# A change to a kernel

A Trainium2 kernel in raw Bass. Each change is traced through the code before it is run; then its result is given, and at the end why.

## The inputs

From the reference program:

~~~python
kernel_name = 'mk_perceiver_d2_seqx_r4_0c5ecc'
~~~

The reference program's inputs, by name, type and shape:

~~~text
x: float32 [16, 64, 256]
ctx_768: float32 [16, 1601, 192]
L0_xattn_wq: float32 [256, 256]
L0_xattn_bq: float32 [256]
L0_xattn_wk: float32 [192, 256]
L0_xattn_bk: float32 [256]
L0_xattn_wv: float32 [192, 256]
L0_xattn_bv: float32 [256]
L0_xattn_wo: float32 [256, 256]
L0_xattn_bo: float32 [256]
L0_attn_norm_w: float32 [256]
L0_attn_Wq: float32 [256, 1024]
L0_attn_Wkv: float32 [256, 1024]
L0_attn_Wout: float32 [512, 256]
L0_attn_q_gamma: float32 [16, 64]
L0_attn_k_gamma: float32 [8, 64]
L0_ffn_w1: float32 [256, 1024]
L0_ffn_b1: float32 [1024]
L0_ffn_w2: float32 [1024, 256]
L0_ffn_b2: float32 [256]
L1_xattn_Wq: float32 [256, 512]
L1_xattn_Wk: float32 [192, 512]
L1_xattn_Wv: float32 [192, 512]
L1_xattn_Wo: float32 [512, 256]
L1_xattn_bo: float32 [256]
L1_attn_t_k: float32 [256, 256]
L1_attn_t_v: float32 [256, 256]
L1_attn_t_q: float32 [256, 256]
L1_attn_W1: float32 [64, 256]
L1_attn_b1: float32 [64]
L1_attn_W2: float32 [256, 64]
L1_attn_b2: float32 [256]
L1_ffn_ln_gamma: float32 [256]
L1_ffn_ln_beta: float32 [256]
L1_ffn_router_w: float32 [8, 256]
L1_ffn_gate_up_w: float32 [8, 1536, 256]
L1_ffn_down_w: float32 [8, 256, 768]
L1_ffn_shared_gate_up_w: float32 [512, 256]
L1_ffn_shared_down_w: float32 [256, 256]
~~~

## The kernel

This version passes the check below. Parts that the changes do not touch are left out, as marked.

~~~python
from contextlib import ExitStack
import concourse.bass as bass
from concourse import mybir
F32 = mybir.dt.float32
F32R = mybir.dt.float32r
I32 = mybir.dt.int32
U32 = mybir.dt.uint32
ALU = mybir.AluOpType
ACT = mybir.ActivationFunctionType
AX = mybir.AxisListType
NB, NQ, D, DC, NK = 16, 64, 256, 192, 1601
NT = 8
KT = 13
NS = 23
KL = NK - 12 * 128
# ... lines 16 to 18 left out
    def at(self, event=None, by=1):
        self.n += by
        if event is not None:
            self.value[event] = self.n
        return self.h
    def __call__(self, event):
        return self.h, (self.value[event] if self.counted else 0)
    def now(self):
        return self.h, self.n
class Counted:
    def then_inc(self, sem, by):
        return self
class Counting:
    def wait_ge(self, sem, value):
        return None
# ... lines 34 to 43 left out
    def wait_ge(self, sem, value):
        if value > 0 and self.met.get(id(sem), 0) < value:
            self.met[id(sem)] = value
            self.e.wait_ge(sem, value)
# ... lines 48 to 62 left out
def flat(v):
    return v.rearrange("p a b -> p (a b)")
def mm(e, out, pairs, first=True, last=True):
    n = len(pairs)
    for i, (a, b) in enumerate(pairs):
        m = e.matmul(out, a, b, start=(first and i == 0), stop=(last and i == n - 1))
    return m
class Chip:
    def __init__(self, nc, d, out, ctx):
        self.nc, self.d, self.out, self.ctx, self.signals = nc, d, out, ctx, []
        self.ps = ctx.enter_context(nc.psum_tensor("ps", [128, 8, 512], F32))
# ... lines 74 to 76 left out
        self.hT = self.sb("hT", [128, 2, NT * 128])
        self.ident = self.sb("ident", [128, 128])
        self.small = self.sb("small", [128, 512])
        self.biasb, self.zeros = self.sb("biasb", [128, 256]), self.sb("zeros", [128, 256])
        cc = Carve(self.small)
        self.par, self.parq, self.mask1, self.fold = cc(128, 2), cc(128, 2), cc(128, 2), cc(128, 64)
        self.bq, self.bkc, self.bvc = cc(128, 2), cc(128, 2), cc(128, 2)
        self.eord = cc(128, 8)
        self.normw, self.qg, self.kg, self.b1c = cc(128, 2), cc(128, 8), cc(128, 8), cc(128, 8)
        self.tb1, self.tb2 = cc(128, 1)[0:64], cc(128, 2)
# ... lines 87 to 92 stand in the diff
        self.ys_d = nc.dram_tensor("sum_rows", (128 * 9, D), F32, kind="Internal").ap()
        self.in_x, self.in_const, self.in_wkv, self.in_wqo = self.sig("in_x"), self.sig("in_const"), self.sig("in_wkv"), self.sig("in_wqo")
        self.in_ctx, self.in_bias, self.zeroed = self.sig("in_ctx"), [self.sig(f"in_bias{i}") for i in range(3)], self.sig("zeroed")
        self.in_sa, self.in_ff, self.in_x1 = self.sig("in_sa"), self.sig("in_ff"), self.sig("in_x1")
        self.dv, self.ac, self.po = self.sig("dve_own"), self.sig("act_own"), self.sig("pool_own")
        self.var, self.root, self.normed = self.sig("var"), self.sig("root"), self.sig("normed")
        self.hT_turned, self.hT_act, self.hT_dve = self.sig("hT_turned"), self.sig("hT_act"), self.sig("hT_dve")
        self.biased, self.x_new = self.sig("biased"), self.sig("x_new")
        self.w_hi, self.w_lo = self.sig("w_hi"), self.sig("w_lo")
        self.split_hi, self.split_lo = self.sig("split_hi"), self.sig("split_lo")
        self.scored, self.maxed = self.sig("scored"), self.sig("maxed")
        self.exp_a, self.exp_b = self.sig("exp_a"), self.sig("exp_b")
        self.p_turned, self.p_hi, self.p_lo = self.sig("p_turned"), self.sig("p_hi"), self.sig("p_lo")
        self.summed, self.o_out, self.o_norm, self.o_turned = self.sig("summed"), self.sig("o_out"), self.sig("o_norm"), self.sig("o_turned")
        self.projected, self.a_out = self.sig("projected"), self.sig("a_out")
        self.q_made, self.q_hi, self.q_out, self.q_diag = self.sig("q_made"), self.sig("q_hi"), self.sig("q_out"), self.sig("q_diag")
    def sb(self, name, shape, dt=F32):
        return self.ctx.enter_context(self.nc.sbuf_tensor(name, shape, dt))
    def sig(self, name):
        self.signals.append(Signal(self.ctx.enter_context(self.nc.semaphore("s_" + name))))
        return self.signals[-1]
    def turn(self, e, out, v, k=128):
        return e.transpose(out, v, self.ident[0:k, 0:k])
def moments(c, e, w, tag, t):
# ... lines 117 to 122 stand in the diff
    w.wait_ge(*c.root(tag))
    e.reciprocal(c.rs, c.sd).then_inc(c.dv.at(), 1)
    if rms:
        w.wait_ge(*c.dv.now())
        e.tensor_tensor(c.ss2, c.rs, c.rs, ALU.mult).then_inc(c.dv.at(), 1)
        w.wait_ge(*c.dv.now())
        e.tensor_tensor(c.ss2, c.ss2, c.mv[:, :, 1], ALU.mult).then_inc(c.dv.at(), 1)
        w.wait_ge(*c.dv.now())
        e.tensor_scalar(c.ve, c.ss2, 1.1920929e-07, None, ALU.add).then_inc(c.var.at((tag, "rms")), 1)
        w.wait_ge(*c.root((tag, "rms")))
        e.reciprocal(c.ss2, c.sd).then_inc(c.dv.at(), 1)
        w.wait_ge(*c.dv.now())
        e.tensor_tensor(c.rs, c.rs, c.ss2, ALU.mult).then_inc(c.dv.at(), 1)
    w.wait_ge(*c.dv.now())
    for t in range(NT):
        e.tensor_scalar(c.h[:, t, :], c.x[:, t, :], c.mv[:, t, 0:1], c.rs[:, t:t + 1],
                        ALU.subtract, ALU.mult).then_inc(c.normed.at((tag, t)), 1)
def norm_act(c, e, w, tag, rms=False):
    w.wait_ge(*c.var(tag))
    e.activation(c.sd, c.ve, ACT.Sqrt).then_inc(c.root.at(tag), 1)
    if rms:
        w.wait_ge(*c.var((tag, "rms")))
        e.activation(c.sd, c.ve, ACT.Sqrt).then_inc(c.root.at((tag, "rms")), 1)
def turn_h_pe(c, e, w, tag, taken):
    n = 0
    for half in range(2):
# ... lines 149 to 157 left out
def take_h_act(c, e, w, tag):
    for n in range(4):
        half, k = n // 2, n % 2
        w.wait_ge(*c.hT_turned((tag, n)))
        e.copy(c.hT[:, k, 512 * half:512 * half + 512], c.ps[:, n % 2, :]).then_inc(c.hT_act.at((tag, n)), 1)
def latents(c, first):
    nc, d, ps, hT = c.nc, c.d, c.ps, c.hT
    arena0, arenaR0 = first
    ar, arr = Carve(arena0), Carve(arenaR0)
    c1h, c1l, c2 = [[arr(128, KT * 128) for _ in range(2)] for _ in range(3)]
    wh, wl = [{k: arr(128, 2, 256) for k in ("wk", "wv")} for _ in range(2)]
    mR, mT, onesR = arr(128, 128), [arr(128, 128) for _ in range(2)], arr(128, 128)
    W = {k: ar(128, 2, 256) for k in ("wq", "wk", "wv", "wo")}
    raw1, raw2 = [[ar(128, NK) for _ in range(2)] for _ in range(2)]
    K = [ar(128, KT * 128) for _ in range(2)]
    V = [ar(128, KT, 256) for _ in range(2)]
    P = [ar(128, 4, 512) for _ in range(3)]
    acc_d, acc_p = ar(128, 4, 128), ar(128, 4, 128)
    va, vb = ar(128, 128), ar(128, 256)
    qT = [ar(128, 2, 128) for _ in range(2)]
# ... lines 178 to 186 left out
    w_hi, w_lo = c.w_hi, c.w_lo
# ... lines 188 to 190 left out
    padded, in_ctx = c.sig("padded"), (c.in_ctx, c.sig("in_ctx_odd"))
# ... lines 192 to 200 left out
    def turns(r):
        return (r + 1) // 2 if r % 2 and 0 <= (r + 1) // 2 < N else None
    def asks(r):
        return (r + 5) // 8 if (r + 5) % 8 == 0 and 1 <= (r + 5) // 8 < NT else None
    def projects(r):
        return NT - 1 if r == LAST else (r - 9) // 8 if r >= 9 and r % 8 == 1 else None
    bank = {}
    def at(*use):
        if use not in bank:
            bank[use] = len(bank) % 8
        return bank[use]
# ... lines 212 to 245 left out
    def sp(e, w):
# ... lines 247 to 251 left out
        def load_raw(b):
            if b >= 2:
                w.wait_ge(*c.split_hi((x0, b - 2, 3)))
                w.wait_ge(*c.split_lo((x0, b - 2, 3)))
            e.dma_start(raw1[b % 2], d["ctxT"][b, 0:128, :]).then_inc(in_ctx[b % 2].at(None, 16), 16)
            e.dma_start(raw2[b % 2][0:64, :], d["ctxT"][b, 128:192, :]).then_inc(in_ctx[b % 2].at(None, 16), 16)
            e.dma_start(raw2[b % 2][64:128, :], d["ctxT"][b, 128:192, :]).then_inc(in_ctx[b % 2].at((x0, b), 16), 16)
# ... lines 259 to 269 left out
    def pe(e, w):
# ... lines 271 to 279 left out
        def keys(n, i):
            b, f, k = n // 2, slice(128 * (n % 2), 128 * (n % 2) + 128), columns(i)[0]
            H, L, h, l, m = wh["wk"], wl["wk"], c1h[b % 2], c1l[b % 2], c2[b % 2]
# ... lines 283 to 292 left out
        def vals(b, p):
            H, L, h, l, m = wh["wv"], wl["wv"], c1h[b % 2], c1l[b % 2], c2[b % 2]
# ... lines 295 to 316 left out
        def queries(tile):
            w.wait_ge(*c.hT_act((x0, 3)))
            w.wait_ge(*c.in_wqo("wo"))
            bk = take("q", tile)
            for g in range(2):
                a = mm(e, ps[:, bk, 128 * g:128 * g + 128],
                       [(W["wq"][:, k, 128 * g:128 * g + 128], hT[:, k, 128 * tile:128 * tile + 128]) for k in range(2)])
            a.then_inc(c.q_made.at((x0, tile)), 1)
            emptied[bk] = c.q_out((x0, tile))
# ... lines 326 to 381 left out
            mm(e, ps[:, bk, 0:256], [(aT[:, g, :], W["wo"][:, g, :]) for g in range(2)]).then_inc(c.projected.at((x0, tile)), 1)
# ... lines 383 to 408 left out
    def dve(e, w):
        def queries(tile):
            w.wait_ge(*c.q_made((x0, tile)))
            w.wait_ge(*c.in_const("small"))
            if tile >= 2:
                w.wait_ge(*c.q_diag((x0, 4 * tile - 5)))
            bk = at("q", tile)
            for g in range(2):
                e.tensor_scalar(qT[tile % 2][:, g, :], ps[:, bk, 128 * g:128 * g + 128], c.bq[:, g:g + 1], None,
                                ALU.add).then_inc(c.q_out.at((x0, tile) if g else None), 1)
# ... lines 419 to 500 left out
    def act(e, w):
        def split(b, i):
            k = slice(400 * i, 400 * i + 400 + (i == 3))
            w.wait_ge(*in_ctx[b % 2]((x0, b)))
            if b >= 2:
                w.wait_ge(*k_made((2 * b - 3, 3)))
                w.wait_ge(*v_made((b - 2, 6)))
            w.wait_ge(*padded("context"))
            e.copy(c1h[b % 2][:, k], raw1[b % 2][:, k]).then_inc(c.split_hi.at((x0, b, i, 1)), 1)
            e.copy(c2[b % 2][:, k], raw2[b % 2][:, k]).then_inc(c.split_hi.at((x0, b, i)), 1)
# ... lines 511 to 575 left out
    def pool(e, w):
        def split(b, i):
            k = slice(400 * i, 400 * i + 400 + (i == 3))
            w.wait_ge(*c.split_hi((x0, b, i, 1)))
            e.tensor_tensor(c1l[b % 2][:, k], raw1[b % 2][:, k], c1h[b % 2][:, k], ALU.subtract).then_inc(c.po.at(), 1)
            w.wait_ge(*c.split_hi((x0, b, i)))
            w.wait_ge(*c.po.now())
            lo = c2[b % 2][64:128, k]
            e.tensor_tensor(lo, raw2[b % 2][64:128, k], lo, ALU.subtract).then_inc(c.split_lo.at((x0, b, i)), 1)
            w.wait_ge(*c.split_lo((x0, b, i)))
        def blockdiag(n):
            b, g = n // 2, n % 2
            w.wait_ge(*c.q_out((x0, b // 2)))
            w.wait_ge(*c.in_const("small"))
            if n >= 3:
                w.wait_ge(*c.scored((x0, n - 3, 3)))
            q = qT[b // 2 % 2][:, g, 64 * (b % 2):64 * (b % 2) + 64]
            e.tensor_tensor(qd[n % 3], q.unsqueeze(1).broadcast_to([128, 2, 64]), c.parq.unsqueeze(2).broadcast_to([128, 2, 64]),
                            ALU.mult).then_inc(c.q_diag.at((x0, n)), 1)
# ... lines 595 to 610 left out
        def scale(n):
            w.wait_ge(*c.o_out((x0, 2 * n + 1)))
            if n:
                w.wait_ge(*c.o_norm((x0, n - 1)))
            e.tensor_tensor(oS, va, vb[:, 0:128], ALU.add).then_inc(c.po.at(), 1)
# ... lines 616 to 621 stand in the diff
            e.tensor_tensor(wl[k], W[k], wh[k], ALU.subtract).then_inc(w_lo.at(k), 1)
        for i in range(4):
            split(0, i)
        blockdiag(0)
        w.wait_ge(*c.in_bias[0]("in"))
        w.wait_ge(*c.normed((x0, NT - 1)))
        e.tensor_tensor(c.x[:, :, :], c.x[:, :, :], c.biasb[:, :].unsqueeze(1).broadcast_to([128, NT, D]),
                        ALU.add).then_inc(c.biased.at(x0), 1)
# ... lines 630 to 642 left out
    def ended(w):
        w.wait_ge(*c.projected((x0, NT - 1)))
        w.wait_ge(*c.dv(("moments", x0, NT - 1)))
        w.wait_ge(*c.exp_a((x0, N - 1, 3, 3)))
        w.wait_ge(*added_p((N - 1, 3)))
# ... lines 648 to 651 left out
def selfattn(c, m, ended):
    d, ps, psf, hT = c.d, c.ps, c.psf, c.hT
# ... lines 654 to 656 left out
    ar, ah = Carve(m.sa), Carve(flat(c.h[:, :, :]))
# ... lines 658 to 664 left out
    at = Carve(m.sat)
# ... lines 666 to 669 left out
    w_hi, w_lo, ones, h_hi, h_lo = c.w_hi, c.w_lo, c.sig("ones"), c.sig("h_hi"), c.sig("h_lo")
# ... lines 671 to 674 left out
    def bank(t, i):
# ... lines 676 to 678 left out
    def sp(e, w):
        ended(w)
        e.dma_start(caus, d["causal"]).then_inc(in_caus.at("in", 16), 16)
# ... lines 682 to 830 left out
        norm_dve(c, e, w, sa, rms=True)
        for half in range(2):
# ... lines 833 to 894 left out
        norm_act(c, e, w, sa, rms=True)
        for i, j in ((0, 1), (1, 0), (1, 1)):
            split_w(i, j)
        for half in range(2):
# ... lines 899 to 934 left out
    def over(w):
        w.wait_ge(*c.projected((sa, NT - 1)))
        w.wait_ge(*c.dv(("moments", sa, NT - 1)))
# ... lines 938 to 944 stand in the diff
    w1h, w1l = [arr(128, 2, 1024) for _ in range(2)]
    w2h, w2l = [arr(128, 8, 256) for _ in range(2)]
    gTh, gTl = [arr(128, 8, 1024) for _ in range(2)]
    gs = [m.ffg[:, 512 * i:512 * i + 512] for i in range(2)]
    ff = "ff"
    w_hi, w_lo = c.w_hi, c.w_lo
    up, gelu, g_hi, g_lo, down = c.sig("up"), c.sig("gelu"), c.sig("g_hi"), c.sig("g_lo"), c.sig("down")
    def sp(e, w):
        ended(w)
# ... lines 954 to 959 stand in the diff
        for n in range(16):
            half, f = n // 8, n % 8
            u, o, bank = slice(512 * half, 512 * half + 512), slice(128 * f, 128 * f + 128), 2 + n % 4
            w.wait_ge(*c.hT_dve((ff, 3)))
            w.wait_ge(*w_lo("w1"))
            if n >= 4:
                w.wait_ge(*gelu(n - 4))
            mm(e, ps[:, bank, :], [pair for k in range(2) for pair in (
                (w1h[:, k, o], hTh[:, k, u]), (w1h[:, k, o], hTl[:, k, u]), (w1l[:, k, o], hTh[:, k, u]))]).then_inc(up.at(n), 1)
        for t in range(NT):
            bank, o = 6 + t % 2, slice(128 * t, 128 * t + 128)
            w.wait_ge(*g_lo(7 if t < 4 else 15))
            w.wait_ge(*w_lo("w2"))
            if t >= 2:
# ... lines 974 to 979 stand in the diff
        for n in range(4):
            half, k = n // 2, n % 2
            u = slice(512 * half, 512 * half + 512)
            w.wait_ge(*c.hT_act((ff, n)))
            e.tensor_tensor(hTl[:, k, u], ps[:, n % 2, :], hTh[:, k, u], ALU.subtract).then_inc(c.hT_dve.at((ff, n)), 1)
        for n in range(16):
            half, f = n // 8, n % 8
            u = slice(512 * half, 512 * half + 512)
            w.wait_ge(*g_hi(n))
            e.tensor_tensor(gTl[:, f, u], gs[n % 2], gTh[:, f, u], ALU.subtract).then_inc(g_lo.at(n), 1)
        for t in range(NT):
            w.wait_ge(*down(t))
# ... lines 992 to 998 stand in the diff
        e.copy(w1h, m.fw1).then_inc(w_hi.at("w1"), 1)
        e.copy(w2h, m.fw2).then_inc(w_hi.at("w2"), 1)
        norm_act(c, e, w, ff)
        for n in range(4):
            half, k = n // 2, n % 2
            w.wait_ge(*c.hT_turned((ff, n)))
            e.copy(hTh[:, k, 512 * half:512 * half + 512], ps[:, n % 2, :]).then_inc(c.hT_act.at((ff, n)), 1)
        for n in range(16):
            half, f = n // 8, n % 8
            w.wait_ge(*up(n))
            if n >= 2:
                w.wait_ge(*g_lo(n - 2))
# ... lines 1011 to 1016 stand in the diff
            w.wait_ge(*w_hi(k))
            e.tensor_tensor(lo, v, hi, ALU.subtract).then_inc(w_lo.at(k), 1)
        w.wait_ge(*c.in_bias[1]("in"))
# ... lines 1020 to 1032 stand in the diff
    NP = H // 2
    NH = hpg * 64
    aw, ar, arr = Carve(m.wsb), Carve(m.arena), Carve(m.arenaR)
    raw2, P, rawn = aw(128, NK), aw(128, NK), aw(128, KT, 192)
    qT = [aw(128, G, 128) for _ in range(2)]
    qbd = [aw(128, H, 64) for _ in range(2)]
    oBA, oM = aw(128, G, 2, 128), ar(128, G, 128)
    On = [ar(128, 192) for _ in range(2)]
    Ol = ar(128, 192)
# ... lines 1042 to 1058 stand in the diff
        m = n - 2
        return (m // NP // 2, m % NP) if m >= 0 and m // NP % 2 == 1 else None
    def projects(n):
        m = n - 3
        return m // NP // 2 if m >= 0 and m % NP == NP - 1 and m // NP % 2 == 1 else None
# ... lines 1064 to 1122 stand in the diff
            p.then_inc(c.p_turned.at((x1, n, g)), 1)
            taken[bank] = c.p_lo((x1, n, g))
        def scores(n, i):
            b, j = n // NP, n % NP
            a = b % 2
            u = 400 if i < 3 else 402
# ... lines 1129 to 1134 stand in the diff
            w.wait_ge(*c2_lo((b, i)))
            o = ps[:, i, 0:u]
            e.matmul(o, qh[:, 0, q], c1h[a][:, k], start=True, stop=False)
            e.matmul(o, qh[:, 0, q], c1l[a][:, k], start=False, stop=False)
            e.matmul(o, ql[:, 0, q], c1h[a][:, k], start=False, stop=False)
            e.matmul(o, qh[:, 1, q], c2[a][:, k], start=False, stop=False)
            e.matmul(o, ql[:, 1, q], c2[a][:, k], start=False, stop=True).then_inc(c.scored.at((x1, n, i)), 1)
        def values(n, part):
# ... lines 1143 to 1150 stand in the diff
                e.matmul(o, PTh[:, t, :], v[:, t, 0:386], start=(t == 0), stop=False)
                e.matmul(o[:, 0:256], PTl[:, t, :], v[:, t, 0:256], start=False, stop=False)
            if part == 2:
                t = KT - 1
                e.matmul(o[:, 0:256], PTl[0:KL, t, :], v[0:KL, t, 0:256], start=False, stop=False)
                e.matmul(o, PTh[0:KL, t, :], v[0:KL, t, 0:386], start=False, stop=True).then_inc(c.summed.at((x1, n)), 1)
        def turn(n):
            w.wait_ge(*c.o_norm((x1, n)))
            w.wait_ge(*bank7[0])
            c.turn(e, ps[:, 7, 0:128], On[n % 2][:, 0:128])
            c.turn(e, ps[:, 7, 128:256], On[n % 2][:, 64:192]).then_inc(c.o_turned.at((x1, n)), 1)
            bank7[0] = o_take(n)
        def head_values(tile, g):
            w.wait_ge(*o_take((2 * tile + 1) * NP + g))
            w.wait_ge(*bank7[0])
            pairs = [(W["wv"][:, g, 0, :], oBA[:, g, 0, :]), (W["wv"][:, g, 1, :], oBA[:, g, 1, :]), (W["wv"][:, g, 2, :], oM[:, g, :])]
            mm(e, ps[:, 7, 0:128], pairs).then_inc(va_made.at((tile, g)), 1)
            bank7[0] = c.a_out((x1, tile, g))
        def project(tile):
            w.wait_ge(*c.a_out((x1, tile, G - 1)))
# ... lines 1171 to 1181 stand in the diff
                project(projects(n))
            if asks(n) is not None:
                queries(asks(n))
# ... lines 1185 to 1196 left out
            if n >= 2:
                turn(n - 2)
            if 1 <= n <= N:
# ... lines 1200 to 1205 stand in the diff
                absorb(b + 1, j)
# ... lines 1207 to 1227 stand in the diff
            w.wait_ge(*c.p_hi((x1, n, g)))
            e.tensor_tensor(lo, ps[0:k, 4 + g % 2, 0:u], hi, ALU.subtract).then_inc(c.p_lo.at((x1, n, g)), 1)
        def maximum(n, i):
            w.wait_ge(*c.scored((x1, n, i)))
# ... lines 1232 to 1234 left out
        def values(n):
# ... lines 1236 to 1243 left out
            e.scalar_tensor_tensor(On[n % 2], o[:, 0:192], r, Ol, ALU.mult, ALU.add).then_inc(c.o_norm.at((x1, n)), 1)
        def turn(n):
            b, j = n // NP, n % NP
            k = slice(64 * (b % 2), 64 * (b % 2) + 64)
            w.wait_ge(*c.o_turned((x1, n)))
            if b >= 2:
                w.wait_ge(*va_made((b // 2 - 1, j)))
            e.tensor_copy(oBA[:, j, :, k], ps[:, 7, 64:192].rearrange("p (a q) -> p a q", a=2)).then_inc(o_take.at(), 1)
            e.tensor_copy(oM[0:64, j, k], ps[0:64, 7, 0:64]).then_inc(o_take.at(), 1)
            e.tensor_copy(oM[64:128, j, k], ps[64:128, 7, 192:256]).then_inc(o_take.at(n), 1)
        def project(tile):
            w.wait_ge(*c.projected((x1, tile)))
            w.wait_ge(*c.biased(x1))
# ... lines 1257 to 1280 stand in the diff
            if n < N:
                maximum(n, 0)
# ... lines 1283 to 1286 left out
            if n < N:
                maximum(n, 2)
# ... lines 1289 to 1317 stand in the diff
            if n:
                w.wait_ge(*c.summed((x1, n - 1)))
            e.copy(flat(PTh[0:k, 4 * g:4 * g + u // 128, :]), ps[0:k, 4 + g % 2, 0:u]).then_inc(c.p_hi.at((x1, n, g)), 1)
        def head_values(tile, g):
            w.wait_ge(*va_made((tile, g)))
# ... lines 1323 to 1335 stand in the diff
                p_high(n - 1, 0)
                p_high(n - 1, 1)
                p_high(n - 1, 2)
                p_high(n - 1, 3)
            if n < N:
# ... lines 1341 to 1343 left out
                else:
                    w.wait_ge(*c.split_lo((x1, 0, 3)))
                    w.wait_ge(*c.split_hi((x1, 0, 3)))
                e.activation(P[:, 0:1200].rearrange("p (a b) -> p a b", b=400), ps[:, 0:3, 0:400], ACT.Exp,
# ... lines 1348 to 1374 stand in the diff
            if b >= 2:
                w.wait_ge(*c.summed((x1, (b - 1) * NP - 1)))
            t0, t1 = (0, 4, 7, 10)[i], (4, 7, 10, 12)[i]
            for k, t in [(128, slice(t0, t1))] + ([(KL, slice(12, 13))] if i == 3 else []):
                e.tensor_copy(o[0:k, t, 0:192], rawn[0:k, t, :]).then_inc(c.po.at(), 1)
# ... lines 1380 to 1389 stand in the diff
                        ALU.add).then_inc(c.biased.at(x1), 1)
# ... lines 1391 to 1408 stand in the diff
    ar = Carve(m.third)
# ... lines 1410 to 1439 left out
    def taken(n):
# ... lines 1441 to 1458 left out
    def sp(e, w):
        ended(w)
        for dst, k in ((tk, "t_k"), (tv, "t_v"), (tq, "t_q")):
            e.dma_start(dst, d[k]).then_inc(in_t.at(k, 16), 16)
        for dst, k in ((W1T, "t_W1T"), (W2T[0:64], "t_W2T"), (W2, "t_W2")):
            e.dma_start(dst, d[k]).then_inc(in_p.at(k, 16), 16)
        w.wait_ge(*c.zeroed("rows"))
        for dst, k in ((m.sgu, "m_sgu"), (m.sdn, "m_sdn"), (m.rw, "m_rw"), (c.zeros[:, 0:137], "mc2"), (m.mc, "mc")):
            e.dma_start(dst, d[k]).then_inc(m.in_shared.at(k, 16), 16)
        for i in range(8):
            e.dma_start(m.gu[:, 3072 * i:3072 * i + 3072], d["m_gu"][i].rearrange("p a b -> p (a b)")).then_inc(m.in_gu.at(i, 16), 16)
    def pe(e, w):
# ... lines 1471 to 1532 left out
        def second(t):
# ... lines 1534 to 1753 left out
    def over(w):
        w.wait_ge(*turned(NT - 1))
        w.wait_ge(*c.dv(("moments", tt, NT - 1)))
        w.wait_ge(*acted(NB))
        w.wait_ge(*ans(NB - 1))
    return pe, dve, act, pool, sp, over
def moe(c, m, ended):
    d, ps, hT, x = c.d, c.ps, c.hT, c.x
    gu, dn, sgu, sdn, rw = m.gu, m.dn, m.sgu, m.sdn, m.rw
    ar = Carve(m.rest)
# ... lines 1764 to 1798 left out
    def sp(e, w):
# ... lines 1800 to 1805 left out
        for half in range(2):
# ... lines 1807 to 1810 left out
    def pe(e, w):
# ... lines 1812 to 1865 left out
        def down(i):
            bank = (5, 7)[i % 2]
# ... lines 1868 to 1913 left out
    def dve(e, w):
# ... lines 1915 to 1949 left out
        def down(i):
            w.wait_ge(*y_made(i))
            if i >= 2:
                w.wait_ge(*added(i - 2))
            e.tensor_scalar(yS[i % 2], ps[:, (5, 7)[i % 2], 0:256], gate[:, i:i + 1], None, ALU.mult).then_inc(y_out.at(i), 1)
# ... lines 1955 to 1961 left out
        L = ps[:, 6, 0:64].rearrange("p (t e) -> p t e", e=8)
# ... lines 1963 to 2045 left out
        e.tensor_scalar(itu, texp[0:1, :], 7.0, 3072.0, ALU.min, ALU.mult).then_inc(routing.at("up"), 1)
        e.tensor_scalar(itd, texp[0:1, :], 7.0, 1536.0, ALU.min, ALU.mult).then_inc(routing.at("down"), 1)
# ... lines 2048 to 2094 left out
        for half in range(2):
# ... lines 2096 to 2132 left out
class Memory:
    pass
def program(nc, d, out):
    ctx = ExitStack()
    with ctx:
        c, m = Chip(nc, d, out, ctx), Memory()
        with ExitStack() as first:
            arenaR0 = first.enter_context(nc.sbuf_tensor("arenaR0", [128, 12600], F32R))
            arena0 = first.enter_context(nc.sbuf_tensor("arena0", [128, 28000], F32))
        second = ExitStack()
        m.wsb = second.enter_context(nc.sbuf_tensor("wsb", [128, 9216], F32))
# ... lines 2144 to 2146 left out
        with ExitStack() as sa_ctx:
# ... lines 2148 to 2150 left out
            m.sat = sa_ctx.enter_context(nc.sbuf_tensor("sat", [128, 7168], F32))
        wx = Carve(second.enter_context(nc.sbuf_tensor("wx", [128, 5184], F32)))
        m.X1 = dict(wq=wx(128, 2, 512), wk=wx(128, 4, 256), wv=wx(128, 4, 3, 128), wo=wx(128, 4, 256))
# ... lines 2154 to 2161 stand in the diff
        m.sgu, m.sdn, m.rw, m.mc = cs(128, 2, 512), cs(128, 2, 256), cs(128, 2, 8), cs(128, 328 + NS)
        with ExitStack() as third:
            m.third = third.enter_context(nc.sbuf_tensor("third", [128, 17400], F32))
        m.dn = c.sb("dn", [128, 8 * 1536])
        m.rest = c.sb("rest", [128, 6800])
        m.irest = c.sb("irest", [128, 72], I32)
# ... lines 2168 to 2175 stand in the diff
            x0_pe(e, w)
            sa_pe(e, w)
            ff_pe(e, w)
# ... lines 2179 to 2235 left out
def layout(np, i):
# ... lines 2237 to 2251 left out
    def col(v, n):
# ... lines 2253 to 2285 left out
    first, second = wv[:, 0::2], wv[:, 1::2]
# ... lines 2287 to 2319 left out
~~~

## The check

Each version is built for the chip and then run in the instruction-level simulator with its race detector on. The run must end, and the outputs must be finite and agree with the reference within bounds. A version can fail by a data race, a semaphore race, a deadlock, NaN or inf, wrong values, a read of memory that it has not written, or a refusal by the build. The simulator fills memory that was never written with NaN and refuses most reads of bytes that still belong to an earlier tile. The race detector takes semaphore waits and drains, with what follows from them, as order. Queue order serves between TensorE's matmuls and transposes, except in the row-tile case below; on another engine it does not order a compute instruction's write after an earlier compute instruction's read, whatever the distance. It also counts as data races, when nothing orders them, two engines on one PSUM bank and 32-partition quadrant, reads included; two matmuls from different row tiles of one tiling mode into one bank and quadrant; and two Pool instructions in which different Q7 cores both read or both write the same 16 partitions, the cores being counted from each operand's start partition. A wait on an engine's compute instruction covers its earlier compute instructions. Most reads of SBUF or PSUM bytes last written under another tensor's name are refused, padding included.

## Change 1, to the kernel above

~~~diff
--- before.py
+++ after.py
@@ -87,6 +87,7 @@
         self.lng, self.lnb = cc(128, 2), cc(128, 2)
         self.n_const = cc.off
         self.st, self.mv = cc(128, NT, 6), cc(128, NT, 2)
+        self.half = cc(128, 1)
         self.ve, self.sd, self.rs = cc(128, NT), cc(128, NT), cc(128, NT)
         self.ss2 = cc(128, NT)
         self.xs_d = nc.dram_tensor("h_rows", (128 * 9, D), F32, kind="Internal").ap()
@@ -117,6 +118,26 @@
     e.bn_stats(c.st[:, t, :], c.x[:, t, :]).then_inc(c.dv.at(), 1)
     w.wait_ge(*c.dv.now())
     e.bn_aggr(c.mv[:, t, :], c.st[:, t, :]).then_inc(c.dv.at(("moments", tag, t)), 1)
+def root_pool(c, e, w, tag, t):
+    ve, rs, s = c.ve[:, t:t + 1], c.rs[:, t:t + 1], c.ss2[:, t:t + 1]
+    w.wait_ge(*c.dv(("moments", tag, t)))
+    e.tensor_scalar(ve, c.mv[:, t, 1:2], 1e-5, None, ALU.add).then_inc(c.po.at(), 1)
+    w.wait_ge(*c.po.now())
+    w.wait_ge(*c.po("half"))
+    e.tensor_tensor(rs, ve, c.half, ALU.pow).then_inc(c.po.at(), 1)
+    w.wait_ge(*c.po.now())
+    e.tensor_tensor(s, ve, rs, ALU.mult).then_inc(c.po.at(), 1)
+    w.wait_ge(*c.po.now())
+    e.tensor_tensor(s, s, rs, ALU.mult).then_inc(c.po.at(), 1)
+    w.wait_ge(*c.po.now())
+    e.tensor_scalar(s, s, -0.5, 1.5, ALU.mult, ALU.add).then_inc(c.po.at(), 1)
+    w.wait_ge(*c.po.now())
+    e.tensor_tensor(rs, rs, s, ALU.mult).then_inc(c.po.at(("rooted", tag, t)), 1)
+    w.wait_ge(*c.po.now())
+def norm_tile(c, e, w, tag, t):
+    w.wait_ge(*c.po(("rooted", tag, t)))
+    e.tensor_scalar(c.h[:, t, :], c.x[:, t, :], c.mv[:, t, 0:1], c.rs[:, t:t + 1],
+                    ALU.subtract, ALU.mult).then_inc(c.normed.at((tag, t)), 1)
 def norm_dve(c, e, w, tag, rms=False):
     w.wait_ge(*c.dv.now())
     e.tensor_scalar(c.ve, c.mv[:, :, 1], 1e-5, None, ALU.add).then_inc(c.var.at(tag), 1)
@@ -616,6 +637,7 @@
             w.wait_ge(*c.po.now())
             w.wait_ge(*c.dv(("inverted", n)))
             e.tensor_tensor(oS, oS, rS, ALU.mult).then_inc(c.po.at(("scaled", n)), 1)
+        e.memset(c.half, -0.5).then_inc(c.po.at("half"), 1)
         e.memset(c.zeros[:, :], 0.0).then_inc(c.po.at("zeros"), 1)
         for k in ("wk", "wv"):
             w.wait_ge(*w_hi(k))
@@ -938,7 +960,7 @@
         w.wait_ge(*c.a_out((sa, NT - 1)))
         w.wait_ge(*q_unit(NT - 1))
     return pe, dve, act, pool, sp, over
-def ffn(c, m, ended):
+def ffn(c, m, ended, then):
     d, ps = c.d, c.ps
     arr = Carve(m.ffa)
     hTh, hTl = [arr(128, 2, 1024) for _ in range(2)]
@@ -954,6 +976,7 @@
         for k in ("wq", "wk", "wv", "wo"):
             e.dma_start(m.X1[k], d["x1_" + k]).then_inc(c.in_x1.at(k, 16), 16)
         e.dma_start(c.biasb[:, :], d["f_b2"].partition_broadcast(128)).then_inc(c.in_bias[1].at("in", 16), 16)
+        then.sp(e, w)
     def pe(e, w):
         ended(w)
         turn_h_pe(c, e, w, ff, c.hT_dve)
@@ -974,6 +997,7 @@
                 w.wait_ge(*c.x_new((ff, t - 2)))
             mm(e, ps[:, bank, 0:256], [pair for f in range(8) for pair in (
                 (gTh[:, f, o], w2h[:, f, :]), (gTh[:, f, o], w2l[:, f, :]), (gTl[:, f, o], w2h[:, f, :]))]).then_inc(down.at(t), 1)
+            then.pe(e, w, t)
     def dve(e, w):
         ended(w)
         norm_dve(c, e, w, ff)
@@ -992,7 +1016,8 @@
             w.wait_ge(*c.biased(ff))
             e.tensor_tensor(c.x[:, t, :], ps[:, 6 + t % 2, 0:256], c.x[:, t, :], ALU.add).then_inc(c.x_new.at((ff, t)), 1)
             w.wait_ge(*c.x_new((ff, t)))
-            moments(c, e, w, ff, t)
+            moments(c, e, w, "x1", t)
+            then.dve(e, w, t)
     def act(e, w):
         ended(w)
         w.wait_ge(*c.in_ff("f_w2"))
@@ -1011,6 +1036,7 @@
             e.activation(gs[n % 2], ps[:, 2 + n % 4, :], ACT.Gelu, bias=c.b1c[:, f:f + 1]).then_inc(gelu.at(n), 1)
             w.wait_ge(*gelu(n))
             e.copy(gTh[:, f, 512 * half:512 * half + 512], gs[n % 2]).then_inc(g_hi.at(n), 1)
+        then.act(e, w)
     def pool(e, w):
         ended(w)
         for k, v, hi, lo in (("w1", m.fw1, w1h, w1l), ("w2", m.fw2, w2h, w2l)):
@@ -1020,13 +1046,14 @@
         w.wait_ge(*c.normed((ff, NT - 1)))
         e.tensor_tensor(c.x[:, :, :], c.x[:, :, :], c.biasb[:, :].unsqueeze(1).broadcast_to([128, NT, D]),
                         ALU.add).then_inc(c.biased.at(ff), 1)
-    def over(w):
-        w.wait_ge(*down(NT - 1))
-        w.wait_ge(*c.dv(("moments", ff, NT - 1)))
-        w.wait_ge(*g_hi(15))
-        w.wait_ge(*c.biased(ff))
-    return pe, dve, act, pool, sp, over
-def xattn(c, m, ended):
+        for t in range(NT):
+            then.pool(e, w, t)
+    def split(w):
+        w.wait_ge(*w_lo("w2"))
+    def upped(w):
+        w.wait_ge(*up(15))
+    return pe, dve, act, pool, sp, split, upped
+def xattn(c, m, ahead, sa_ended, w_split, up_ended):
     d, ps, hT, W = c.d, c.ps, c.hT, m.X1
     G, hpg = 4, 2
     H = G * hpg
@@ -1042,17 +1069,24 @@
     aT = ar(128, G, 128)
     mx4, mx = [ar(128, 4) for _ in range(2)], [ar(128, 1) for _ in range(2)]
     rc = [ar(128, 1) for _ in range(2)]
-    c1h, c1l, c2 = [[arr(128, NK + 1) for _ in range(2)] for _ in range(3)]
+    c1h, c1l, c2 = [[arr(128, NK + 1)] for _ in range(3)]
+    qh, ql = [arr(128, 2, H * 64) for _ in range(2)]
+    for v in (c1h, c1l, c2):
+        v.append(arr(128, NK + 1))
     cN = [arr(128, KT, 386) for _ in range(2)]
     PTh, PTl = [arr(128, KT, 128) for _ in range(2)]
-    qh, ql = [arr(128, 2, H * 64) for _ in range(2)]
+    rawB = ar(128, NK)
     x1 = "x1"
     N = NP * NB
     in_cn, c2_lo, cn_made = c.sig("in_cn"), c.sig("c2_lo"), c.sig("cn_made")
     absorbed, qa_hi, qa_lo = c.sig("absorbed"), c.sig("qa_hi"), c.sig("qa_lo")
     o_take, va_made = c.sig("o_take"), c.sig("va_made")
     def raw1(b):
-        return flat(c.h[:, :, :])[:, 0:NK] if b else P
+        return rawB if b else P
+    def q_bank(tile):
+        return 7 if tile else 1
+    def a_bank(b, g):
+        return 7 if b else 2 + g
     def piece(i):
         return slice(400 * i, 400 * i + 400 + (i == 3))
     def has_values(n):
@@ -1064,59 +1098,79 @@
     def asks(n):
         b = n // NP + 1
         return b // 2 if n % NP == 0 and b < NB and b % 2 == 0 else None
+    def turns(n):
+        return (n + 5) // 8 if (n + 5) % 8 == 0 and 1 <= (n + 5) // 8 < NT else None
+    def load_raw(e, w, b):
+        if b:
+            w.wait_ge(*c.split_hi((x1, b - 1, 3)))
+            w.wait_ge(*c.split_lo((x1, b - 1, 3)))
+            w.wait_ge(*c2_lo((b - 1, 3)))
+        e.dma_start(raw1(b), d["ctxT"][b, 0:128, :]).then_inc(c.in_ctx.at(None, 16), 16)
+        e.dma_start(raw2[0:64, :], d["ctxT"][b, 128:192, :]).then_inc(c.in_ctx.at(None, 16), 16)
+        e.dma_start(raw2[64:128, :], d["ctxT"][b, 128:192, :]).then_inc(c.in_ctx.at((x1, b), 16), 16)
+    def load_cn(e, w, b):
+        if b:
+            w.wait_ge(*cn_made((b - 1, 3)))
+        else:
+            w_split(w)
+        e.dma_start(rawn[:, 0:12, :], d["ctx"][b, 0:1536, :].rearrange("(t p) c -> p t c", p=128)).then_inc(in_cn.at(None, 16), 16)
+        e.dma_start(rawn[0:KL, 12, :], d["ctx"][b, 1536:NK, :]).then_inc(in_cn.at(b, 16), 16)
+    def sp_ahead(e, w):
+        sa_ended(w)
+        load_raw(e, w, 0)
+        load_cn(e, w, 0)
     def sp(e, w):
-        ended(w)
+        w.wait_ge(*c.biased("ff"))
         e.dma_start(c.biasb[:, :], d["x1_bo"].partition_broadcast(128)).then_inc(c.in_bias[2].at("in", 16), 16)
-        def load_raw(b):
-            if b:
-                w.wait_ge(*c.split_hi((x1, b - 1, 3)))
-                w.wait_ge(*c.split_lo((x1, b - 1, 3)))
-                w.wait_ge(*c2_lo((b - 1, 3)))
-            e.dma_start(raw1(b), d["ctxT"][b, 0:128, :]).then_inc(c.in_ctx.at(None, 16), 16)
-            e.dma_start(raw2[0:64, :], d["ctxT"][b, 128:192, :]).then_inc(c.in_ctx.at(None, 16), 16)
-            e.dma_start(raw2[64:128, :], d["ctxT"][b, 128:192, :]).then_inc(c.in_ctx.at((x1, b), 16), 16)
-        def load_cn(b):
-            if b:
-                w.wait_ge(*cn_made((b - 1, 3)))
-            else:
-                w.wait_ge(*c.dv("x1 pads"))
-            e.dma_start(rawn[:, 0:12, :], d["ctx"][b, 0:1536, :].rearrange("(t p) c -> p t c", p=128)).then_inc(in_cn.at(None, 16), 16)
-            e.dma_start(rawn[0:KL, 12, :], d["ctx"][b, 1536:NK, :]).then_inc(in_cn.at(b, 16), 16)
-        load_raw(0)
-        load_cn(0)
-        w.wait_ge(*c.hT_act((x1, 3)))
-        load_raw(1)
-        load_cn(1)
-        for b in range(2, NB):
-            load_raw(b)
-            load_cn(b)
+        for b in range(1, NB):
+            load_raw(e, w, b)
+            load_cn(e, w, b)
+    def queries_pe(e, w, tile):
+        w.wait_ge(*c.hT_act((x1, tile)))
+        w.wait_ge(*c.in_x1("wo"))
+        for g in range(G):
+            p = mm(e, ps[:, q_bank(tile), 128 * g:128 * g + 128],
+                   [(W["wq"][:, k, 128 * g:128 * g + 128], hT[:, k, 128 * tile:128 * tile + 128]) for k in range(2)])
+        p.then_inc(c.q_made.at((x1, tile)), 1)
+    def absorb_pe(e, w, b, g):
+        qs = flat(qbd[b % 2][:, g * hpg:(g + 1) * hpg, :])
+        w.wait_ge(*c.q_diag((x1, b)))
+        w.wait_ge(*c.in_x1("wo"))
+        for part in range(2):
+            p = e.matmul(ps[:, a_bank(b, g), NH * part:NH * part + NH], W["wk"][:, g, 128 * part:128 * part + 128], qs, start=True, stop=True)
+        p.then_inc(absorbed.at((b, g)), 1)
+    def turn_tile_pe(e, w, tile):
+        w.wait_ge(*c.normed((x1, tile)))
+        for k in range(2):
+            p = c.turn(e, ps[:, 7 if tile else 0, 128 * k:128 * k + 128], c.h[:, tile, 128 * k:128 * k + 128])
+        p.then_inc(c.hT_turned.at((x1, tile)), 1)
+    def pe_ahead(e, w, t):
+        if t == 2:
+            turn_tile_pe(e, w, 0)
+        if t == 3:
+            queries_pe(e, w, 0)
+        if t == 5:
+            for g in range(G):
+                absorb_pe(e, w, 0, g)
     def pe(e, w):
-        bank7 = [None]
-        taken = {4: None, 5: None}
+        bank7 = [c.x_new(("ff", NT - 1))]
+        taken = {4: qa_lo((0, 2)), 5: qa_lo((0, 3))}
+        def turn_tile(tile):
+            w.wait_ge(*bank7[0])
+            turn_tile_pe(e, w, tile)
+            bank7[0] = c.hT_act((x1, tile))
         def queries(tile):
-            w.wait_ge(*c.hT_act((x1, 3)))
-            w.wait_ge(*c.in_x1("wo"))
-            if bank7[0] is not None:
-                w.wait_ge(*bank7[0])
-            for g in range(G):
-                p = mm(e, ps[:, 7, 128 * g:128 * g + 128],
-                       [(W["wq"][:, k, 128 * g:128 * g + 128], hT[:, k, 128 * tile:128 * tile + 128]) for k in range(2)])
-            p.then_inc(c.q_made.at((x1, tile)), 1)
+            w.wait_ge(*bank7[0])
+            queries_pe(e, w, tile)
             bank7[0] = c.q_out((x1, tile))
         def absorb(b, g):
-            qs = flat(qbd[b % 2][:, g * hpg:(g + 1) * hpg, :])
-            w.wait_ge(*c.q_diag((x1, b)))
-            w.wait_ge(*c.in_x1("wo"))
             w.wait_ge(*bank7[0])
-            for part in range(2):
-                p = e.matmul(ps[:, 7, NH * part:NH * part + NH], W["wk"][:, g, 128 * part:128 * part + 128], qs, start=True, stop=True)
-            p.then_inc(absorbed.at((b, g)), 1)
+            absorb_pe(e, w, b, g)
             bank7[0] = qa_lo((b, g))
         def turn_p(n, g):
             bank = 4 + g % 2
             w.wait_ge(*c.exp_b((x1, n)))
-            if taken[bank] is not None:
-                w.wait_ge(*taken[bank])
+            w.wait_ge(*taken[bank])
             for t in range(4 * g, min(4 * g + 4, KT)):
                 k = 128 if t < 12 else KL
                 p = c.turn(e, ps[0:k, bank, 128 * (t % 4):128 * (t % 4) + 128], P[:, 128 * t:128 * t + k])
@@ -1129,6 +1183,8 @@
             q, k = slice(128 * j, 128 * j + 128), slice(400 * i, 400 * i + u)
             if n:
                 w.wait_ge(*(c.exp_a if i < 3 else c.exp_b)((x1, n - 1)))
+            else:
+                w.wait_ge(*(c.hT_act((x1, 0)), c.q_out((x1, 0)), qa_lo((0, 0)), qa_lo((0, 1)))[i])
             w.wait_ge(*qa_lo((b, j)))
             w.wait_ge(*c.split_hi((x1, b, i)))
             w.wait_ge(*c.split_lo((x1, b, i)))
@@ -1143,8 +1199,7 @@
             o, v = ps[:, 6, 0:386], cN[n // NP % 2]
             if part == 0:
                 w.wait_ge(*c.p_lo((x1, n, 3)))
-                if n:
-                    w.wait_ge(*c.o_norm((x1, n - 1)))
+                w.wait_ge(*(c.o_norm((x1, n - 1)) if n else c.x_new(("ff", NT - 2))))
                 w.wait_ge(*cn_made((n // NP, 3)))
                 w.wait_ge(*c.dv("x1 pads"))
             for t in range(4 * part, 4 * part + 4):
@@ -1171,11 +1226,6 @@
             w.wait_ge(*bank7[0])
             mm(e, ps[:, 7, 0:256], [(aT[:, g, :], W["wo"][:, g, :]) for g in range(G)]).then_inc(c.projected.at((x1, tile)), 1)
             bank7[0] = c.x_new((x1, tile))
-        ended(w)
-        turn_h_pe(c, e, w, x1, c.hT_act)
-        queries(0)
-        for g in range(G):
-            absorb(0, g)
         for n in range(N + 2):
             b, j = n // NP, n % NP
             if projects(n) is not None:
@@ -1200,6 +1250,8 @@
                 values(n - 1, 0)
             if has_values(n):
                 head_values(*has_values(n))
+            if turns(n) is not None:
+                turn_tile(turns(n))
             if 1 <= n <= N:
                 values(n - 1, 1)
             if n < N and b + 1 < NB:
@@ -1207,21 +1259,37 @@
             if 1 <= n <= N:
                 values(n - 1, 2)
         project(NT - 1)
+    def split_low(e, w, b, i):
+        a, k = b % 2, piece(i)
+        w.wait_ge(*c.split_hi((x1, b, i)))
+        e.tensor_tensor(c2[a][64:128, k], raw2[64:128, k], c2[a][64:128, k], ALU.subtract).then_inc(c2_lo.at((b, i)), 1)
+    def queries_dve(e, w, tile):
+        w.wait_ge(*c.q_made((x1, tile)))
+        if tile >= 2:
+            w.wait_ge(*c.q_diag((x1, 2 * tile - 3)))
+        e.tensor_copy(qT[tile % 2], ps[:, q_bank(tile), 0:128 * G].rearrange("p (g n) -> p g n", n=128)).then_inc(c.q_out.at((x1, tile)), 1)
+    def absorb_dve(e, w, b, g):
+        k = slice(g * NH, (g + 1) * NH)
+        w.wait_ge(*qa_hi((b, g)))
+        e.tensor_tensor(ql[:, :, k], ps[:, a_bank(b, g), 0:2 * NH].rearrange("p (a c) -> p a c", c=NH), qh[:, :, k],
+                        ALU.subtract).then_inc(qa_lo.at((b, g)), 1)
+    def context_pads(e, a):
+        for v in (c1h, c1l, c2):
+            e.memset(v[a][:, NK:NK + 1].bitcast(F32), 0.0).then_inc(c.dv.at(("context pads", a)), 1)
+    def dve_ahead(e, w, t):
+        if t == 0:
+            up_ended(w)
+            context_pads(e, 0)
+        else:
+            norm_tile(c, e, w, x1, t - 1)
+        if t in (1, 2, 4, 5):
+            split_low(e, w, 0, (1, 2, 4, 5).index(t))
+        if t == 3:
+            queries_dve(e, w, 0)
+        if t == 6:
+            for g in range(G):
+                absorb_dve(e, w, 0, g)
     def dve(e, w):
-        def split_low(b, i):
-            a, k = b % 2, piece(i)
-            w.wait_ge(*c.split_hi((x1, b, i)))
-            e.tensor_tensor(c2[a][64:128, k], raw2[64:128, k], c2[a][64:128, k], ALU.subtract).then_inc(c2_lo.at((b, i)), 1)
-        def queries(tile):
-            w.wait_ge(*c.q_made((x1, tile)))
-            if tile >= 2:
-                w.wait_ge(*c.q_diag((x1, 2 * tile - 3)))
-            e.tensor_copy(qT[tile % 2], ps[:, 7, 0:128 * G].rearrange("p (g n) -> p g n", n=128)).then_inc(c.q_out.at((x1, tile)), 1)
-        def absorb(b, g):
-            k = slice(g * NH, (g + 1) * NH)
-            w.wait_ge(*qa_hi((b, g)))
-            e.tensor_tensor(ql[:, :, k], ps[:, 7, 0:2 * NH].rearrange("p (a c) -> p a c", c=NH), qh[:, :, k],
-                            ALU.subtract).then_inc(qa_lo.at((b, g)), 1)
         def p_low(n, g):
             k, u = (128, 512) if g < 3 else (KL, 128)
             hi, lo = [flat(v[0:k, 4 * g:4 * g + u // 128, :]) for v in (PTh, PTl)]
@@ -1257,24 +1325,16 @@
             e.tensor_tensor(c.x[:, tile, :], ps[:, 7, 0:256], c.x[:, tile, :], ALU.add).then_inc(c.x_new.at((x1, tile)), 1)
             w.wait_ge(*c.x_new((x1, tile)))
             moments(c, e, w, x1, tile)
-        ended(w)
         for a in range(2):
             for col, v in ((192, 1.0), (193, 0.0)):
-                e.memset(cN[a][:, :, col:col + 1].bitcast(F32), v).then_inc(c.dv.at(), 1)
-            for v in (c1h, c1l, c2):
-                e.memset(v[a][:, NK:NK + 1].bitcast(F32), 0.0).then_inc(c.dv.at("x1 pads"), 1)
-        norm_dve(c, e, w, x1)
-        for i in range(4):
-            split_low(0, i)
-        queries(0)
-        for g in range(G):
-            absorb(0, g)
+                e.memset(cN[a][:, :, col:col + 1].bitcast(F32), v).then_inc(c.dv.at("x1 pads"), 1)
+        context_pads(e, 1)
         for n in range(N + 2):
             b, j = n // NP, n % NP
             if projects(n) is not None:
                 project(projects(n))
             if asks(n) is not None:
-                queries(asks(n))
+                queries_dve(e, w, asks(n))
             if 1 <= n <= N:
                 p_low(n - 1, 0)
                 p_low(n - 1, 1)
@@ -1289,29 +1349,41 @@
                 maximum(n, 3)
                 w.wait_ge(*c.dv.now())
                 e.tensor_reduce(mx[n % 2], mx4[n % 2], AX.X, ALU.max, negate=True).then_inc(c.maxed.at((x1, n)), 1)
+            if n == 0:
+                norm_tile(c, e, w, x1, NT - 1)
             if n >= 2:
                 turn(n - 2)
             if n < N and b + 1 < NB:
-                split_low(b + 1, j)
-                absorb(b + 1, j)
+                split_low(e, w, b + 1, j)
+                absorb_dve(e, w, b + 1, j)
             if 1 <= n <= N:
                 values(n - 1)
         project(NT - 1)
+    def split_act(e, w, b, i):
+        a, k = b % 2, piece(i)
+        w.wait_ge(*c.in_ctx((x1, b)))
+        if b >= 2:
+            w.wait_ge(*c.scored((x1, (b - 1) * NP - 1, 3)))
+        w.wait_ge(*c.dv(("context pads", a)))
+        e.copy(c1h[a][:, k], raw1(b)[:, k]).then_inc(c.split_hi.at((x1, b, i, 1)), 1)
+        e.copy(c2[a][:, k], raw2[:, k]).then_inc(c.split_hi.at((x1, b, i)), 1)
+    def absorb_act(e, w, b, g):
+        k = slice(g * NH, (g + 1) * NH)
+        w.wait_ge(*absorbed((b, g)))
+        if b:
+            w.wait_ge(*c.scored((x1, (b - 1) * NP + g, 3)))
+        e.copy(qh[:, :, k], ps[:, a_bank(b, g), 0:2 * NH].rearrange("p (a c) -> p a c", c=NH)).then_inc(qa_hi.at((b, g)), 1)
+    def take_tile(e, w, tile):
+        w.wait_ge(*c.hT_turned((x1, tile)))
+        e.copy(hT[:, :, 128 * tile:128 * tile + 128], ps[:, 7 if tile else 0, 0:256].rearrange("p (k n) -> p k n", k=2)
+               ).then_inc(c.hT_act.at((x1, tile)), 1)
+    def act_ahead(e, w):
+        for i in range(4):
+            split_act(e, w, 0, i)
+        take_tile(e, w, 0)
+        for g in range(G):
+            absorb_act(e, w, 0, g)
     def act(e, w):
-        def split(b, i):
-            a, k = b % 2, piece(i)
-            w.wait_ge(*c.in_ctx((x1, b)))
-            if b >= 2:
-                w.wait_ge(*c.scored((x1, (b - 1) * NP - 1, 3)))
-            w.wait_ge(*c.dv("x1 pads"))
-            e.copy(c1h[a][:, k], raw1(b)[:, k]).then_inc(c.split_hi.at((x1, b, i, 1)), 1)
-            e.copy(c2[a][:, k], raw2[:, k]).then_inc(c.split_hi.at((x1, b, i)), 1)
-        def absorb(b, g):
-            k = slice(g * NH, (g + 1) * NH)
-            w.wait_ge(*absorbed((b, g)))
-            if b:
-                w.wait_ge(*c.scored((x1, (b - 1) * NP + g, 3)))
-            e.copy(qh[:, :, k], ps[:, 7, 0:2 * NH].rearrange("p (a c) -> p a c", c=NH)).then_inc(qa_hi.at((b, g)), 1)
         def p_high(n, g):
             k, u = (128, 512) if g < 3 else (KL, 128)
             w.wait_ge(*c.p_turned((x1, n, g)))
@@ -1323,13 +1395,6 @@
             if tile:
                 w.wait_ge(*c.projected((x1, tile - 1)))
             e.copy(aT[:, g, :], ps[:, 7, 0:128]).then_inc(c.a_out.at((x1, tile, g)), 1)
-        ended(w)
-        norm_act(c, e, w, x1)
-        for i in range(4):
-            split(0, i)
-        take_h_act(c, e, w, x1)
-        for g in range(G):
-            absorb(0, g)
         for n in range(N + 2):
             b, j = n // NP, n % NP
             if 1 <= n <= N:
@@ -1348,27 +1413,35 @@
                              bias=mx[n % 2]).then_inc(c.exp_a.at((x1, n)), 1)
                 e.activation(P[:, 1200:NK], ps[:, 3, 0:401], ACT.Exp, bias=mx[n % 2]).then_inc(c.exp_b.at((x1, n)), 1)
                 if b + 1 < NB:
-                    split(b + 1, j)
+                    split_act(e, w, b + 1, j)
             if has_values(n):
                 head_values(*has_values(n))
+            if turns(n) is not None:
+                take_tile(e, w, turns(n))
             if n < N and b + 1 < NB:
-                absorb(b + 1, j)
+                absorb_act(e, w, b + 1, j)
+    def split_pool(e, w, b, i):
+        a, k = b % 2, piece(i)
+        w.wait_ge(*c.split_hi((x1, b, i, 1)))
+        e.tensor_tensor(c1l[a][:, k], raw1(b)[:, k], c1h[a][:, k], ALU.subtract).then_inc(c.split_lo.at((x1, b, i)), 1)
+    def blockdiag(e, w, b):
+        i = b % 2
+        v = qT[b // 2 % 2][:, :, 64 * i:64 * i + 64]
+        w.wait_ge(*c.q_out((x1, b // 2)))
+        if b >= 2:
+            w.wait_ge(*absorbed((b - 2, G - 1)))
+        w.wait_ge(*c.in_const("small"))
+        for g in range(G):
+            a = e.tensor_tensor(qbd[i][:, g * hpg:(g + 1) * hpg, :], v[:, g, :].unsqueeze(1).broadcast_to([128, hpg, 64]),
+                                c.mask1.unsqueeze(2).broadcast_to([128, hpg, 64]), ALU.mult)
+            a.then_inc(c.q_diag.at((x1, b) if g == G - 1 else None), 1)
+    def pool_ahead(e, w, t):
+        root_pool(c, e, w, x1, t)
+        if t in (0, 1, 4, 5):
+            split_pool(e, w, 0, (0, 1, 4, 5).index(t))
+        if t == 3:
+            blockdiag(e, w, 0)
     def pool(e, w):
-        def split(b, i):
-            a, k = b % 2, piece(i)
-            w.wait_ge(*c.split_hi((x1, b, i, 1)))
-            e.tensor_tensor(c1l[a][:, k], raw1(b)[:, k], c1h[a][:, k], ALU.subtract).then_inc(c.split_lo.at((x1, b, i)), 1)
-        def blockdiag(b):
-            i = b % 2
-            v = qT[b // 2 % 2][:, :, 64 * i:64 * i + 64]
-            w.wait_ge(*c.q_out((x1, b // 2)))
-            if b >= 2:
-                w.wait_ge(*absorbed((b - 2, G - 1)))
-            w.wait_ge(*c.in_const("small"))
-            for g in range(G):
-                a = e.tensor_tensor(qbd[i][:, g * hpg:(g + 1) * hpg, :], v[:, g, :].unsqueeze(1).broadcast_to([128, hpg, 64]),
-                                    c.mask1.unsqueeze(2).broadcast_to([128, hpg, 64]), ALU.mult)
-                a.then_inc(c.q_diag.at((x1, b) if g == G - 1 else None), 1)
         def split_keys(b, i):
             o = cN[b % 2]
             w.wait_ge(*in_cn(b))
@@ -1380,10 +1453,8 @@
                 w.wait_ge(*c.po.now())
                 a = e.tensor_tensor(o[0:k, t, 194:386], rawn[0:k, t, :], o[0:k, t, 0:192], ALU.subtract)
                 a.then_inc(cn_made.at((b, i)), 1)
-        ended(w)
         for i in range(4):
-            split(0, i)
-        blockdiag(0)
+            split_keys(0, i)
         w.wait_ge(*c.in_bias[2]("in"))
         w.wait_ge(*c.normed((x1, NT - 1)))
         e.tensor_tensor(c.x[:, :, :], c.x[:, :, :], c.biasb[:, :].unsqueeze(1).broadcast_to([128, NT, D]),
@@ -1391,18 +1462,16 @@
         for n in range(N):
             b, j = n // NP, n % NP
             if j == 0 and b + 1 < NB:
-                blockdiag(b + 1)
-            if n == 0:
-                for i in range(4):
-                    split_keys(0, i)
+                blockdiag(e, w, b + 1)
             if b + 1 < NB:
-                split(b + 1, j)
+                split_pool(e, w, b + 1, j)
                 split_keys(b + 1, j)
     def over(w):
         w.wait_ge(*c.projected((x1, NT - 1)))
         w.wait_ge(*c.dv(("moments", x1, NT - 1)))
         w.wait_ge(*c.a_out((x1, NT - 1, G - 1)))
         w.wait_ge(*cn_made((NB - 1, 3)))
+    ahead.pe, ahead.dve, ahead.act, ahead.pool, ahead.sp = pe_ahead, dve_ahead, act_ahead, pool_ahead, sp_ahead
     return pe, dve, act, pool, sp, over
 def memory(c, m, ended):
     d, ps, hT = c.d, c.ps, c.hT
@@ -2154,8 +2223,8 @@
         with ExitStack() as ff_ctx:
             m.ffa = ff_ctx.enter_context(nc.sbuf_tensor("ffa", [128, 28672], F32R))
             m.ffg = ff_ctx.enter_context(nc.sbuf_tensor("ffg", [128, 1024], F32))
-        m.arena = second.enter_context(nc.sbuf_tensor("arena", [128, 2400], F32))
         m.arenaR = second.enter_context(nc.sbuf_tensor("arenaR", [128, 27080], F32R))
+        m.arena = second.enter_context(nc.sbuf_tensor("arena", [128, 2400 + NK], F32))
         second.close()
         m.gu = c.sb("gu", [128, 8 * 3072])
         cs = Carve(c.sb("cs", [128, 1880 + NS]))
@@ -2168,8 +2237,9 @@
         m.in_shared, m.in_gu, m.stored = c.sig("in_shared"), c.sig("in_gu"), c.sig("stored")
         x0_pe, x0_dve, x0_act, x0_pool, x0_sp, x0_over, ctx_done = latents(c, (arena0, arenaR0))
         sa_pe, sa_dve, sa_act, sa_pool, sa_sp, sa_over = selfattn(c, m, x0_over)
-        ff_pe, ff_dve, ff_act, ff_pool, ff_sp, ff_over = ffn(c, m, sa_over)
-        x1_pe, x1_dve, x1_act, x1_pool, x1_sp, x1_over = xattn(c, m, ff_over)
+        ahead = Memory()
+        ff_pe, ff_dve, ff_act, ff_pool, ff_sp, ff_split, ff_upped = ffn(c, m, sa_over, ahead)
+        x1_pe, x1_dve, x1_act, x1_pool, x1_sp, x1_over = xattn(c, m, ahead, sa_over, ff_split, ff_upped)
         tt_pe, tt_dve, tt_act, tt_pool, tt_sp, tt_over = memory(c, m, x1_over)
         mo_pe, mo_dve, mo_act, mo_pool, mo_sp = moe(c, m, tt_over)
         def tensor(e, w):
~~~

### Trace

1. The hunks in order.
 - `Chip`: carves `half` (one column of `small`).
 - `root_pool` and `norm_tile` are new. They touch `ve`, `rs`, `ss2`, `half`, `h`, `mv`, `x`, and the signals `po`, `dv`, `normed`.
 - `latents` pool: a memset of `c.half` to -0.5.
 - `ffn`: takes `then`, calls its per-engine parts, changes the moments tag to `"x1"`, and replaces `over` by `split` and `upped`.
 - `xattn` buffers: `qh`/`ql` are moved, the second context copies come later, and `rawB` replaces the use of `c.h`.
 - `xattn` helpers: new `q_bank`, `a_bank`, `turns`. Loads, queries, absorb and splits are lifted out to serve the ahead parts, on banks 0 to 3.
 - Main loops: `ended`, the whole-tensor norm and the first trips are removed. Tiles 1 to 7 are turned inside the loop, and first-use waits are added for banks 4 to 7 and 0 to 2.
 - Pool: `split_keys(0, i)` comes before the bias add.
 - `program`: `arenaR` is allocated before `arena`, which grows by 1601 columns. The wiring uses `ahead`.

2. Carve of `small`. Counting the printed carves gives 70 + 6 + 8 + 26 + 3 + 4 = 117 constants. With `st` 48, `mv` 16, `half` 1, three of 8 and `ss2` 8, the end is 214, below 512. `half` is written by Pool before its own `w.wait_ge(*c.po("half"))`, so the read has a writer and an order. Closed.

3. Operands and arithmetic of `root_pool`. All operands are SBUF fp32 columns, so Pool touches no PSUM. With y = v^-0.5, the following lines form y·(1.5 − 0.5·v·y·y), a Newton step. Each step waits on `c.po.now()`. The Trainium skill does not say whether Pool's `pow` is accepted; nothing printed refuses it.

4. Does the ahead part overwrite live FFN bytes? In `ffa`, `hTh`/`hTl` are columns 0..4096, `w1h`/`w1l` 4096..8192, `w2h`/`w2l` 8192..12288, and `gTh`/`gTl` 12288..28672. In `arenaR`, the first `c1h`, `c1l`, `c2` fill 0..4806 and `qh`, `ql` 4806..6854. That lies wholly on bytes read only by the up matmuls. `up_ended(w)` waits for `up(15)`, the pads follow it on DVE, and ACT waits `c.dv(("context pads", 0))`. Pool waits `split_hi`. The chain covers the first copies. The second copies begin at 6854 and reach `w2h`. Their pads are issued after DVE has waited `down(7)`, and ACT waits for those pads. Closed.

5. Is `rawB` safe from `ffg`? If `arena` starts where `arenaR` ends, at 27080, `rawB` begins about 1612 columns later, near 28692, over `ffg` at 28672..29696. `load_raw` for b = 1 waits `split_hi((x1, 0, 3))`, `split_lo((x1, 0, 3))` and `c2_lo((0, 3))`. ACT issues `split_hi` and DVE issues `c2_lo` after their last uses of `gs`, and a wait on an engine's compute instruction covers its earlier compute instructions. Closed.

6. PSUM banks used ahead: 0 for the turn, 1 for the queries, 2 to 5 for absorb. Banks 2 to 5 also serve the up matmuls. The absorb of batch 0 is issued at t = 5, after DVE and ACT have finished with gelu 15. Down uses banks 6 and 7. In the main part, bank 7 opens with `c.x_new(("ff", NT - 1))` and bank 6 waits `c.x_new(("ff", NT - 2))`. The scores of n = 0 wait for the consumers of banks 0, 1, 2 and 3. That agrees with the users listed.

7. Trip t = 0 of the ahead handshake. DVE in `ffn` runs `moments(c, e, w, "x1", t)`, whose last line is `e.bn_aggr(...).then_inc(c.dv.at(("moments", tag, t)), 1)`. Pool's first line is `w.wait_ge(*c.dv(("moments", tag, t)))` with tag `x1 = "x1"`. Is that key unique? `xattn`'s `project(tile)` still ends with `moments(c, e, w, x1, tile)`. For tile 0 it records the same key, ("moments", "x1", 0). The earlier tag `ff` had kept the two apart.

8. What does a repeated key return? `at` does `self.value[event] = self.n`, which overwrites. `__call__` returns `self.value[event]` once counted. A counting pass over the engines therefore leaves the value of the last writer, the moments of `project(0)`. If Pool's real code is made before DVE's, it finds that value from the counting pass. If it is made after DVE's, the dictionary has been rewritten in the same order and ends on the same late value. The engine functions are called whole (`x0_pe`, `sa_pe`, `ff_pe` in `tensor`), so Pool's code is not interleaved between the two DVE records. The left-out lines of `Signal` are not shown, but `at` and `__call__` are.

9. How late is that value? `projects(n)` gives tile 0 when m = n − 3 has m % 4 == 3 and m // 4 odd, so m = 7 and n = 10. DVE must therefore finish eight FFN tiles and ten trips of the cross-attention loop before `dv` reaches the number that Pool wants in `root_pool(..., 0)`.

10. Can DVE get there? At t = 1 DVE runs `norm_tile(c, e, w, x1, 0)`, which begins `w.wait_ge(*c.po(("rooted", tag, t)))`. Pool increments that only at the end of `root_pool` for tile 0, behind its first wait. DVE is held at FFN tile 1 with `dv` just past the moments of that tile. Pool is held for a `dv` count hundreds of instructions later on that same DVE queue. No other engine increments `dv`, and no bypass exists. This is a cycle on every schedule.

11. Could `w.wait_ge`'s filter skip Pool's wait? It skips only when `self.met` already holds a value at least as large. Pool's earlier `dv` waits, such as `c.dv(("inverted", n))`, are from earlier layers and hold smaller counts. The wait is issued.

12. The effect on the rest. PE's `queries_pe` at t = 3 needs `hT_act`, which needs PE's turn of tile 0. That turn needs `normed((x1, 0))`, which DVE never signals. PE stops at its t = 2 turn, ACT stops in `take_tile`, and SP stops once `c.biased("ff")` is past and the splits are missing. No data race is needed for the failure: buffer ordering in steps 4 to 6 closes, and the over-late wait adds order rather than removing it.

13. Weighing. Acceptance of `pow` by the build is the open point ahead of any run. The duplicated ("moments", "x1", t) key is certain from the printed lines and stops Pool and DVE against each other at FFN tile 1. The forecast is a deadlock.

Verdict before the run: it deadlocks (chance of passing: 4 in 100).

### Result

The version deadlocked.

~~~text
DeadlockException: Deadlock detected!
simulate(): machine quiescent with 63 timeline(s) still parked — deadlock:
  core 0 I-19349: parked on SemWait { wait: SyncWait { sync_type: semaphore, id: 114, ant_name: Some("s_pool_own"), wait_mode: sem_ge_imm, wait_value: Some(136), wait_reg: None }, receive_overhead_ns: 7 }
  core 0 I-24716: parked on SemWait { wait: SyncWait { sync_type: semaphore, id: 118, ant_name: Some("s_hT_turned"), wait_mode: sem_ge_imm, wait_value: Some(13), wait_reg: None }, receive_overhead_ns: 8 }
[cut]
~~~

## Trying a fix

Steps 7 to 10 found it: the doubled `("moments", "x1", t)` key. I-19349 waits for `s_pool_own` 136, likely tile 0's "rooted"; I-24716 waits for `s_hT_turned` 13, tile 0's turn after twelve earlier ones. The list is cut. FFN's moments need their own key, awaited by `root_pool`.

~~~diff
--- before.py
+++ after.py
@@ -121,5 +121,5 @@
 def root_pool(c, e, w, tag, t):
     ve, rs, s = c.ve[:, t:t + 1], c.rs[:, t:t + 1], c.ss2[:, t:t + 1]
-    w.wait_ge(*c.dv(("moments", tag, t)))
+    w.wait_ge(*c.dv(("moments", "ff", t)))
     e.tensor_scalar(ve, c.mv[:, t, 1:2], 1e-5, None, ALU.add).then_inc(c.po.at(), 1)
     w.wait_ge(*c.po.now())
@@ -1017,5 +1017,5 @@
             e.tensor_tensor(c.x[:, t, :], ps[:, 6 + t % 2, 0:256], c.x[:, t, :], ALU.add).then_inc(c.x_new.at((ff, t)), 1)
             w.wait_ge(*c.x_new((ff, t)))
-            moments(c, e, w, "x1", t)
+            moments(c, e, w, ff, t)
             then.dve(e, w, t)
     def act(e, w):
~~~

Pool now waits for the count that DVE reaches at FFN tile t, so `rooted`, `normed` and the turn of tile 0 can follow. The key of `project` stays for `over`. No increment or space is added. The remaining risk is a fault hidden by the stop: bytes of `wsb` in left-out carves, or an ordering in the overlapped part. The printed handshakes and banks trace through without a cycle, so a pass is likely. Chance of passing: 84 in 100.

The patched version passed the check.

The run confirms that separate keys for the FFN's moments and those of `project` remove the deadlock; the patched version was not run on a chip. The patch cures the fault, adds no order and gives up nothing of the change. `root_pool` now names "ff" outright, which fits its one printed caller. The twelve earlier turns rest partly on left-out self-attention lines, and the run does not test that count or the reading of 136.

## Why change 1 failed

A table of events that stores one count per key, filled by a counting pass, gives the count stored last to every waiter whose code is not made between the records of that key. That rule comes from the kernel's own `at` and `__call__`. Before the change, the tag `ff` kept the FFN's moments apart from those that `project` records. The emitted waits form a cycle between two queues, so a chip would hang as well (not run).

The trace in hindsight. The forecast was right, and steps 7 to 10 decided it.

Step 1, "on banks 0 to 3": `a_bank` gives 2 + g with g up to 3, so the ahead parts use banks 0 to 5, as step 6 states. Step 1, "banks 4 to 7 and 0 to 2": the tuple indexed by `[i]` has four entries, so 0 to 3. Step 4, "read only by the up matmuls": DVE also reads `hTh` and Pool reads `w1h`.

Step 8 rested partly on left-out lines of `Signal`; the runs support it. The build accepted `pow`, settling step 3's doubt there. The trace named no second fault, and the pass of the patched version showed none.

To carry over. When a change gives an event a new key, check whether a later call records the same key. A table that keeps the last count is right for a wait meant for the last record, as with the pads here, but it turns a wait meant for an earlier record into one on a later instruction.
